# A change to a kernel

A Trainium2 kernel in Tile. Each change is traced through the code before it is run; then its result is given, and at the end why.

## The reference

~~~python
import numpy as np
import jax
import jax.numpy as jnp
def _softmax(x, axis=-1):
    return jax.nn.softmax(x, axis=axis)
def _gelu(x):
    return jax.nn.gelu(x, approximate=True)
def _silu(x):
    return jax.nn.silu(x)
def _sigmoid(x):
    return jax.nn.sigmoid(x)
def _layernorm(x, axis=-1, eps=1e-5):
    m = jnp.mean(x, axis=axis, keepdims=True)
    v = jnp.var(x, axis=axis, keepdims=True)
    return (x - m) / jnp.sqrt(v + eps)
def _scatter_add(tgt, idx, src, axis=0):
    return tgt.at[idx].add(src)
def _segment_sum(src, seg, n):
    return jax.ops.segment_sum(src, seg, n)
kernel_name = 'mk_adj_preln_d1_adj_256_f98fdc'
def setup_inputs(seed: int = 0):
    np.random.seed(seed)
    _w = jnp.asarray
    def _rec_inputs():
        import jax
        import jax.numpy as jnp
        _gk = jax.random.key(seed)
        x = -0.0005207 + 1.001 * jax.random.normal(jax.random.fold_in(_gk, 1), (3327, 256), jnp.float32)
        _a = jax.random.bernoulli(jax.random.fold_in(_gk, 2), 0.00120228, (3327, 3327))
        _a = jnp.logical_or(_a, jnp.eye(3327, dtype=bool))
        _af = _a.astype(jnp.float32)
        _af = _af * jax.random.uniform(jax.random.fold_in(_gk, 3), (3327, 3327), jnp.float32, 0.05, 1)
        adj = _af
        return x, adj
    x, adj = _rec_inputs()
    def _L0_gnn_setup():
        import jax, jax.numpy as jnp
        import numpy as np
        D_IN = 256
        D_ATTN = 64
        STEPS = 2
        TOP_P = 0.9
        TAU = 1.0
        LN_EPS = 1e-05
        N_NODES = 8192
        def _top_p_attention(X, W1, W2, W3):
            q = X @ W1.T @ W2.T
            k = X @ W3.T
            logits = q @ k.T / TAU
            probs = jax.nn.softmax(logits, axis=-1)
            idx = jnp.argsort(-probs, axis=-1)
            sp = jnp.take_along_axis(probs, idx, axis=-1)
            cs = jnp.cumsum(sp, axis=-1)
            keep_sorted = cs - sp < TOP_P
            rows = jnp.arange(probs.shape[0])[:, None]
            mask = jnp.zeros(probs.shape, dtype=bool).at[rows, idx].set(keep_sorted)
            A = probs * mask
            return A / jnp.maximum(A.sum(-1, keepdims=True), 1e-12)
        key = jax.random.key(seed)
        ks = jax.random.split(key, 8)
        N, d, da, steps = (N_NODES, D_IN, D_ATTN, STEPS)
        X = jax.random.normal(ks[0], (N, d), dtype=jnp.float32)
        S = jax.random.uniform(ks[1], (N, N), dtype=jnp.float32)
        W1 = jax.random.normal(ks[2], (da, d), dtype=jnp.float32) / np.sqrt(d)
        W2 = jax.random.normal(ks[3], (da, da), dtype=jnp.float32) / np.sqrt(da)
        W3 = jax.random.normal(ks[4], (da, d), dtype=jnp.float32) / np.sqrt(d)
        U1 = jax.random.normal(ks[5], (steps, d, d), dtype=jnp.float32) / np.sqrt(d)
        U2 = jax.random.normal(ks[6], (steps, d, d), dtype=jnp.float32) / np.sqrt(d)
        ln_g = jnp.ones((d,), dtype=jnp.float32)
        ln_b = jnp.zeros((d,), dtype=jnp.float32)
        return {'X': X, 'S': S, 'W1': W1, 'W2': W2, 'W3': W3, 'U1': U1, 'U2': U2, 'ln_g': ln_g, 'ln_b': ln_b}
    _L0_gnn_all = _L0_gnn_setup()
    _L0_gnn_in = {k: v for k, v in _L0_gnn_all.items() if k in ('W1', 'W2', 'W3', 'U1', 'U2', 'ln_g', 'ln_b', )}
    del _L0_gnn_all
    return {
        "x": x,
        "adj": adj,
        "L0_gnn_W1": _L0_gnn_in["W1"],
        "L0_gnn_W2": _L0_gnn_in["W2"],
        "L0_gnn_W3": _L0_gnn_in["W3"],
        "L0_gnn_U1": _L0_gnn_in["U1"],
        "L0_gnn_U2": _L0_gnn_in["U2"],
        "L0_gnn_ln_g": _L0_gnn_in["ln_g"],
        "L0_gnn_ln_b": _L0_gnn_in["ln_b"],
    }
def reference(x, adj, L0_gnn_W1, L0_gnn_W2, L0_gnn_W3, L0_gnn_U1, L0_gnn_U2, L0_gnn_ln_g, L0_gnn_ln_b):
    import jax
    import jax.numpy as jnp
    def _L0_gnn_ref(X, S, W1, W2, W3, U1, U2, ln_g, ln_b):
        import jax, jax.numpy as jnp
        import numpy as np
        D_IN = 256
        D_ATTN = 64
        STEPS = 2
        TOP_P = 0.9
        TAU = 1.0
        LN_EPS = 1e-05
        N_NODES = 8192
        def _top_p_attention(X, W1, W2, W3):
            q = X @ W1.T @ W2.T
            k = X @ W3.T
            logits = q @ k.T / TAU
            probs = jax.nn.softmax(logits, axis=-1)
            idx = jnp.argsort(-probs, axis=-1)
            sp = jnp.take_along_axis(probs, idx, axis=-1)
            cs = jnp.cumsum(sp, axis=-1)
            keep_sorted = cs - sp < TOP_P
            rows = jnp.arange(probs.shape[0])[:, None]
            mask = jnp.zeros(probs.shape, dtype=bool).at[rows, idx].set(keep_sorted)
            A = probs * mask
            return A / jnp.maximum(A.sum(-1, keepdims=True), 1e-12)
        N = X.shape[0]
        R = S + jnp.eye(N, dtype=X.dtype)
        R = R / R.sum(-1, keepdims=True)
        Z = jnp.zeros_like(X)
        Xf = X
        Xa = X
        for n in range(STEPS):
            A = _top_p_attention(Xa, W1, W2, W3)
            Xf = R @ Xf
            Xa = A @ Xa
            Z = Z + Xf @ U1[n].T + Xa @ U2[n].T
        h = X + Z
        mu = h.mean(-1, keepdims=True)
        var = jnp.mean((h - mu) ** 2, axis=-1, keepdims=True)
        return (h - mu) / jnp.sqrt(var + LN_EPS) * ln_g + ln_b
    h = jnp.maximum(_layernorm(x, axis=-1), 0.0)
    x = x + _L0_gnn_ref(h, adj, L0_gnn_W1, L0_gnn_W2, L0_gnn_W3, L0_gnn_U1, L0_gnn_U2, L0_gnn_ln_g, L0_gnn_ln_b)
    return x
~~~

## The kernel

This version passes the check below. Parts that the changes do not touch are left out, as marked.

~~~python
import math
from contextlib import ExitStack
import concourse.bass as bass
import concourse.tile as tile
from concourse import mybir
from concourse.masks import make_identity
from concourse._compat import with_exitstack
F32 = mybir.dt.float32
I32 = mybir.dt.int32
I16 = mybir.dt.int16
U8 = mybir.dt.uint8
AF = mybir.ActivationFunctionType
ALU = mybir.AluOpType
AX = mybir.AxisListType
PSUM = bass.MemoryType.PSUM
P = 128
N = 3327
D = 256
DA = 64
NT = (N + P - 1) // P
NP = NT * P
ND = D // P
# ... lines 23 to 42 left out
):
    nc = tc.nc
    const = ctx.enter_context(tc.tile_pool(name="const", bufs=1))
    nodes = ctx.enter_context(tc.tile_pool(name="nodes", bufs=1))
    epool = ctx.enter_context(tc.tile_pool(name="e", bufs=4))
    scan = ctx.enter_context(tc.tile_pool(name="scan", bufs=1))
    adjp = ctx.enter_context(tc.tile_pool(name="adjp", bufs=2))
    tpool = ctx.enter_context(tc.tile_pool(name="tpool", bufs=2))
    row = ctx.enter_context(tc.tile_pool(name="row", bufs=2))
    small = ctx.enter_context(tc.tile_pool(name="small", bufs=4))
    ps_l = ctx.enter_context(tc.tile_pool(name="ps_l", bufs=2, space=PSUM))
    ps_t = ctx.enter_context(tc.tile_pool(name="ps_t", bufs=2, space=PSUM))
    ps_a = ctx.enter_context(tc.tile_pool(name="ps_a", bufs=1, space=PSUM))
    ps_r = ctx.enter_context(tc.tile_pool(name="ps_r", bufs=1, space=PSUM))
    ps_m = ctx.enter_context(tc.tile_pool(name="ps_m", bufs=2, space=PSUM))
    x0 = nodes.tile([P, NT, D + 1], F32, tag="x0", name="x0")
    xf1 = nodes.tile([P, NT, D], F32, tag="xf1", name="xf1")
    xa1 = nodes.tile([P, NT, D + 1], F32, tag="xa1", name="xa1")
    kT = nodes.tile([DA, NP], F32, tag="kT", name="kT")
    rrs = nodes.tile([P, NT], F32, tag="rrs", name="rrs")
    for t0 in range(0, NT, 4):
        t1 = min(NT, t0 + 4)
        nc.sync.dma_start(
            x0[:, t0:t1, :D], x[t0 * P : t1 * P].rearrange("(t p) d -> p t d", p=P)
# ... lines 67 to 69 left out
    w1 = const.tile([P, ND, DA], F32, tag="w1", name="w1")
    w3 = const.tile([P, ND, DA], F32, tag="w3", name="w3")
# ... lines 72 to 75 left out
    u1 = const.tile([P, 2, ND, D], F32, tag="u1", name="u1")
    u2 = const.tile([P, 2, ND, D], F32, tag="u2", name="u2")
    gam = const.tile([P, D], F32, tag="gam", name="gam")
    bet = const.tile([P, D], F32, tag="bet", name="bet")
    for n in range(2):
        nc.scalar.dma_start(u1[:, n], u1t[n].rearrange("(c p) e -> p c e", p=P))
# ... lines 82 to 84 left out
    nc.gpsimd.memset(x0[:, :, D : D + 1], 1.0)
# ... lines 86 to 88 left out
    def mean_rstd(rows):
# ... lines 90 to 92 left out
        nc.vector.bn_stats(st, rows)
# ... lines 94 to 97 left out
    def transposed(rows):
        pt = ps_t.tile([P, 4, P], F32, tag="pt", name="pt")
        for c in range(ND):
            nc.tensor.transpose(pt[:, c, :], rows[:, c * P : (c + 1) * P], ident)
        xT = row.tile([P, ND, P], F32, tag="xT", name="xT", bufs=4)
        nc.scalar.copy(xT, pt[:, :ND, :])
        return xT
    def weights(xa, t, z):
        xT = transposed(xa[:, t, :D])
        pq = ps_m.tile([P, D], F32, tag="pm", name="pq")
        for c in range(ND):
            nc.tensor.matmul(pq[:DA, :P], w1[:, c, :], xT[:, c, :], start=c == 0, stop=c == ND - 1)
        q1 = row.tile([DA, P], F32, tag="q1", name="q1")
        nc.scalar.copy(q1, pq[:DA, :P])
        pq2 = ps_m.tile([P, D], F32, tag="pm", name="pq2")
        nc.tensor.matmul(pq2[:DA, :P], w2, q1, start=True, stop=True)
        qT = row.tile([DA, P], F32, tag="qT", name="qT")
        nc.scalar.copy(qT, pq2[:DA, :P])
        e = epool.tile([P, NP], F32, tag="e", name="e")
        for j in range(0, NP, 512):
            w = min(512, NP - j)
            pl = ps_l.tile([P, 512], F32, tag="pl", name="pl")
            nc.tensor.matmul(pl[:, :w], qT, kT[:, j : j + w], start=True, stop=True)
            nc.scalar.copy(e[:, j : j + w], pl[:, :w])
        bias = small.tile([P, 1], F32, tag="bias", name="bias")
        nc.vector.tensor_reduce(bias, e[:, :N], AX.X, ALU.max, negate=True)
        nc.vector.tensor_scalar(bias, bias, math.log(SCALE), None, ALU.add)
        nc.scalar.activation(e[:, :N], e[:, :N], AF.Exp, bias=bias, accum_out=z)
        nc.gpsimd.memset(e[:, N:NP], 0.0)
        return e
    def nucleus(es, z):
        n = len(es)
# ... lines 130 to 139 left out
        for k in range(BITS - 1, -1, -1):
            nc.vector.tensor_scalar(ncand, cand, -1.0, None, ALU.mult)
            for a in range(n):
                ja = scan.tile([P, NP], U8, tag="ja", name="ja")
                nc.scalar.activation(ja, es[a], AF.Relu, bias=ncand[:, a : a + 1],
                                     accum_out=over[:, a : a + 1])
                jv = scan.tile([P, NP], U8, tag="jv", name="jv")
                nc.vector.tensor_scalar(jv, es[a], cand[:, a : a + 1], None, ALU.is_ge, ALU.add,
# ... lines 148 to 158 left out
        for a in range(n):
            c = slice(a, a + 1)
            e = es[a]
            nc.vector.scalar_tensor_tensor(e, e, cand[:, c], e, ALU.is_ge, ALU.mult,
                                           accum_out=mass[:, c])
            eq = scan.tile([P, NP], U8, tag="jv", name="eq")
            nc.vector.tensor_scalar(eq, e, cand[:, c], None, ALU.is_equal)
            nth = scan.tile([P, NP], I16, tag="nth", name="nth")
            nc.vector.tensor_tensor_scan(nth, eq, eq, 0.0, ALU.add, ALU.max)
            nc.vector.tensor_sub(lim[:, c], thr[:, c], mass[:, c])
            nc.vector.scalar_tensor_tensor(lim[:, c], lim[:, c], rc[:, c], nth[:, NP - 1 : NP],
# ... lines 170 to 173 left out
    def attend(e, xa, dst):
        pa = ps_a.tile([P, D + 1], F32, tag="pa", name="pa")
        for j0 in range(0, NT, 4):
            w = min(4, NT - j0)
            pt = ps_t.tile([P, 4, P], F32, tag="pt", name="pt")
            for j in range(w):
                nc.tensor.transpose(pt[:, j, :], e[:, (j0 + j) * P : (j0 + j + 1) * P], ident)
            eT = tpool.tile([P, 4, P], F32, tag="eT", name="eT", bufs=3)
            nc.scalar.copy(eT[:, :w, :], pt[:, :w, :])
            for j in range(w):
                nc.tensor.matmul(pa, eT[:, j, :], xa[:, j0 + j, :],
                                 start=j0 + j == 0, stop=j0 + j == NT - 1)
        ra = small.tile([P, 1], F32, tag="ra", name="ra")
        nc.vector.reciprocal(ra, pa[:, D : D + 1])
        nc.scalar.mul(dst, pa[:, :D], ra)
    def diffuse(xf, t, w, dst):
        pr = ps_r.tile([P, D + 1], F32, tag="pr", name="pr")
        half = NT // 2
        for h in range(2):
            at = adjp.tile([P, half, P], F32, tag="at", name="at")
            nc.sync.dma_start(at, adj[t, :, h * half : (h + 1) * half, :])
            for j in range(half):
                jj = h * half + j
                nc.tensor.matmul(pr[:, :w], at[:, j, :], xf[:, jj, :w],
                                 start=jj == 0, stop=jj == NT - 1)
        if w > D:
            rs = small.tile([P, 1], F32, tag="rs", name="rs")
            nc.vector.tensor_scalar(rs, pr[:, D : D + 1], 1.0, None, ALU.add)
            nc.vector.reciprocal(rrs[:, t : t + 1], rs)
        nc.vector.tensor_tensor(dst, pr[:, :D], xf[:, t, :D], ALU.add)
        nc.gpsimd.tensor_scalar(dst, dst, rrs[:, t : t + 1], None, ALU.mult)
    for t in range(NT):
        mean, rstd = mean_rstd(x0[:, t, :D])
        nc.vector.tensor_scalar(x0[:, t, :D], x0[:, t, :D], mean, rstd, ALU.subtract, ALU.mult)
        nc.vector.tensor_scalar(x0[:, t, :D], x0[:, t, :D], 0.0, None, ALU.max)
    def finish(t, xf2, xa2):
        parts = (
            (transposed(xf1[:, t, :]), u1, 0),
            (transposed(xa1[:, t, :D]), u2, 0),
            (transposed(xf2), u1, 1),
            (transposed(xa2), u2, 1),
        )
        pz = ps_m.tile([P, D], F32, tag="pm", name="pz")
        for i, (xT, u, n) in enumerate(parts):
            for c in range(ND):
                nc.tensor.matmul(pz, xT[:, c, :], u[:, n, c, :],
                                 start=i == 0 and c == 0, stop=i == 3 and c == ND - 1)
        y = row.tile([P, D], F32, tag="y", name="y")
        nc.vector.tensor_tensor(y, pz, x0[:, t, :D], ALU.add)
# ... lines 223 to 232 left out
    for step in range(2):
        xa = (x0, xa1)[step]
        xf = (x0, xf1)[step]
        for t in range(NT):
            xT = transposed(xa[:, t, :D])
            pk = ps_m.tile([P, D], F32, tag="pm", name="pk")
            for c in range(ND):
                nc.tensor.matmul(pk[:DA, :P], w3[:, c, :], xT[:, c, :],
                                 start=c == 0, stop=c == ND - 1)
            nc.scalar.copy(kT[:, t * P : (t + 1) * P], pk[:DA, :P])
        def start(g):
            z = small.tile([P, 2], F32, tag="z", name="z")
            return z, [weights(xa, t, z[:, i : i + 1]) for i, t in enumerate(groups[g])]
        ready = start(0)
        for g, ts in enumerate(groups):
            z, es = ready
            if g + 1 < len(groups):
                ready = start(g + 1)
            xf2s = []
            for t in ts:
                if step == 0:
                    diffuse(xf, t, D + 1, xf1[:, t, :])
                else:
                    xf2s.append(row.tile([P, D], F32, tag="xf2", name="xf2"))
                    diffuse(xf, t, D, xf2s[-1])
            nucleus(es, z)
            for i, t in enumerate(ts):
                if step == 0:
                    attend(es[i], xa, xa1[:, t, :D])
                else:
                    xa2 = row.tile([P, D], F32, tag="xa2", name="xa2")
                    attend(es[i], xa, xa2)
                    finish(t, xf2s[i], xa2)
import itertools
BIG = 1.0e30
SEG = 168
NSEG = -(-NP // SEG)
ROUNDS = (5, 6)
PG = (0.72168716, 3.51308980, -3.48705157)
PK = (3.57528079, -2.54929187, 0.86603878)
OFFSET = (18.0, 14.0)
TOPK = 8 * max(ROUNDS)
LNY = 0.25 * math.log(0.72)
SQG, SQK = ((c[0], c[1] / (2 * c[0]), c[2] - c[1] ** 2 / (4 * c[0])) for c in (PG, PK))
# ... lines 277 to 283 stand in the diff
DIRECT = 4
LIST = 16
KT = DIRECT + 2
IN_ORDER = mybir.DependencyInfo(mybir.DependencyClass.NoSync, mybir.DependencyReason.DATA)
NONE = NP - 1
@with_exitstack
def guess_graph_layer(ctx, tc, x, adj, w1t, w2t, w3t, u1t, u2t, ln_g, ln_b, out, flag):
    nc = tc.nc
    const = ctx.enter_context(tc.tile_pool(name="const", bufs=1))
    nodes = ctx.enter_context(tc.tile_pool(name="nodes", bufs=1))
    scan = ctx.enter_context(tc.tile_pool(name="scan", bufs=1))
    adjp = ctx.enter_context(tc.tile_pool(name="adjp", bufs=3))
    tpool = ctx.enter_context(tc.tile_pool(name="tpool", bufs=3))
    row = ctx.enter_context(tc.tile_pool(name="row", bufs=1))
    dram = ctx.enter_context(tc.tile_pool(name="dram", bufs=1, space=bass.MemoryType.DRAM))
    small = ctx.enter_context(tc.tile_pool(name="small", bufs=4))
    ps_l = ctx.enter_context(tc.tile_pool(name="ps_l", bufs=2, space=PSUM))
    ps_t = ctx.enter_context(tc.tile_pool(name="ps_t", bufs=2, space=PSUM))
    ps_a = ctx.enter_context(tc.tile_pool(name="ps_a", bufs=1, space=PSUM))
    ps_r = ctx.enter_context(tc.tile_pool(name="ps_r", bufs=1, space=PSUM))
    V, G, S, PE = nc.vector, nc.gpsimd, nc.scalar, nc.tensor
    rows_of = lambda t: min(P, N - t * P)
    valid = lambda t: 0 <= t < NT
    S.preload_act_table_set("natural_log_exp_and_others")
    x0 = nodes.tile([P, NT, D], F32, tag="x0", name="x0")
    xw = nodes.tile([P, NT, D], F32, tag="xw", name="xw")
    keys = [nodes.tile([P, HALF, P], F32, tag=f"k{s}", name=f"k{s}") for s in range(2)]
    qry = nodes.tile([P, HALF, P], F32, tag="qry", name="qry")
    es = [nodes.tile([P, NP], F32, tag=f"e{k}", name=f"e{k}") for k in range(4)]
    es += [x0.rearrange("p t d -> p (t d)")[:, k * NP : (k + 1) * NP] for k in range(2)]
    rrs = nodes.tile([P, NT], F32, tag="rrs", name="rrs")
    for t0 in range(0, NT, 2):
        nc.sync.dma_start(
            x0[:, t0 : t0 + 2], x[t0 * P : (t0 + 2) * P].rearrange("(t p) d -> p t d", p=P)
        )
    ident = const.tile([P, P], F32, tag="ident", name="ident")
    make_identity(nc, ident)
    wk = const.tile([P, ND, 3 * DA], F32, tag="wk", name="wk")
    w1r = w1t.rearrange("(c p) a -> p c a", p=P)
    w3r = w3t.rearrange("(c p) a -> p c a", p=P)
    for k, src in enumerate((w3r, w1r, w3r)):
        nc.scalar.dma_start(wk[:, :, k * DA : (k + 1) * DA], src)
    w2d = const.tile([P, P], F32, tag="w2d", name="w2d")
    for h in range(2):
        for c in range(2):
            nc.scalar.dma_start(w2d[h * DA : (h + 1) * DA, c * DA : (c + 1) * DA], w2t)
    u1 = const.tile([P, ND, 2, D], F32, tag="u1", name="u1")
    u2 = const.tile([P, ND, 2, D], F32, tag="u2", name="u2")
    gam = const.tile([P, D], F32, tag="gam", name="gam")
    bet = const.tile([P, D], F32, tag="bet", name="bet")
    for n in range(2):
        nc.scalar.dma_start(u1[:, :, n], u1t[n].rearrange("(c p) e -> p c e", p=P))
    for n in range(2):
# ... lines 337 to 343 stand in the diff
    half = const.tile([P, 3], F32, tag="half", name="half")
    for k, c in enumerate((-0.5, 0.5, -1.0)):
        G.memset(half[:, k : k + 1], c)
    one = const.tile([P, 7], F32, tag="one", name="one")
    for k, c in enumerate((1.0, -1.0, 5.0e-4, SQG[1], SQK[1], math.log(10.0), LNY)):
        G.memset(one[:, k : k + 1], c)
    of_s = const.tile([P, 4], F32, tag="of_s", name="of_s")
    for k, c in enumerate((SQG[0], SQG[2], -SQK[0], -SQK[2])):
        G.memset(of_s[:, k : k + 1], c)
    ones = const.tile([P, 1], F32, tag="ones", name="ones")
    G.memset(ones, 1.0)
    fl = const.tile([P, 1], F32, tag="fl", name="fl")
    G.memset(fl, 0.0)
    gsum = const.tile([DA, 2, DA + 1], F32, tag="gsum", name="gsum")
    G.memset(gsum, 0.0)
    krs = const.tile([P, 2, DA + 1], F32, tag="krs", name="krs")
    G.memset(krs[:, :, DA : DA + 1], 1.0)
    upto = const.tile([P, P], F32, tag="upto", name="upto")
    G.memset(upto, 1.0)
    G.affine_select(upto, upto, pattern=[[1, P]], compare_op=ALU.is_gt, fill=0.0, base=0,
                    channel_multiplier=-1)
    place = const.tile([P, P], F32, tag="place", name="place")
    G.iota(place, pattern=[[1, P]], base=0, channel_multiplier=0, allow_small_or_imprecise_dtypes=True)
    part = const.tile([P, 1], F32, tag="part", name="part")
    G.iota(part, pattern=[[1, 1]], base=0, channel_multiplier=1, allow_small_or_imprecise_dtypes=True)
    back = const.tile([P, NT], F32, tag="back", name="back")
    G.iota(back, pattern=[[-1, NT]], base=NONE, channel_multiplier=-NT, allow_small_or_imprecise_dtypes=True)
    lists = const.tile([P, NT, LIST + 1], F32, tag="lists", name="lists")
    ends = const.tile([P, NT], F32, tag="ends", name="ends")
    over = const.tile([P, NT], F32, tag="over", name="over")
    index = const.tile([P, NT, DIRECT + 1], I32, tag="index", name="index")
    ax = dram.tile([NT, P, D], F32, tag="ax", name="ax")
    bx = dram.tile([P, NT, D + 1], F32, tag="bx", name="bx")
    vx = dram.tile([P, NT, D], F32, tag="vx", name="vx")
    sx = dram.tile([NT, P, D], F32, tag="sx", name="sx")
    cx = dram.tile([NT, P, KT * P], F32, tag="cx", name="cx")
    qm = const.tile([P, 2, 2 * DA + 2], F32, tag="qm", name="qm")
    rec = const.tile([P, 2, 4, NT], F32, tag="rec", name="rec")
    bb = const.tile([P, TOPK + 1], F32, tag="bb", name="bb")
    G.memset(bb[:, 0:1], 0.0)
    pw = ps_t.tile([P, 4, P], F32, tag="pt", name="pw")
    PE.transpose(pw[:, 0, :], w2d, ident)
    w2x = const.tile([P, P], F32, tag="w2x", name="w2x")
    S.copy(w2x, pw[:, 0, :])
    def spread_of(rows):
        st = small.tile([P, 6], F32, tag="bn", name="st")
        mv = small.tile([P, 2], F32, tag="mv", name="mv")
        V.bn_stats(st, rows)
        V.bn_aggr(mv, st)
        return mv
    def inverse(mv):
        rstd = small.tile([P, 1], F32, tag="rstd", name="rstd")
# ... lines 396 to 407 stand in the diff
        j, h = divmod(t, 2)
        pk = ps_t.tile([P, 4, P], F32, tag="pt", name="pk")
        for c in range(ND):
            PE.matmul(pk[:, 0, :], wk[:, c, h * DA : h * DA + P], xT[:, c, :], start=c == 0, stop=c == ND - 1)
        for c in range(ND):
            PE.matmul(pk[:, 1, :DA], xT[:, c, :], wk[:, c, :DA], start=c == 0, stop=c == ND - 1)
        lo, hi = slice(0, DA), slice(DA, P)
        kp, qp = ((lo, hi), (hi, lo))[h]
        kr = krs[:, t % 2, :]
        S.copy(kr[:, :DA], pk[:, 1, :DA])
        S.copy(keys[step][kp, j, :], pk[kp, 0, :])
        S.copy(qry[qp, j, :], pk[qp, 0, :])
        if t in UNCOUNTED[step]:
            return
        yield
        pg = ps_t.tile([P, 4, P], F32, tag="pt", name="pg")
        PE.matmul(pg[:DA, 0, : DA + 1], kr[:, :DA], kr, start=True, stop=True)
        gt = small.tile([DA, DA + 1], F32, tag="gt", name="gt", bufs=2)
        S.copy(gt, pg[:DA, 0, : DA + 1])
        G.tensor_tensor(gsum[:, step, :], gsum[:, step, :], gt, ALU.add)
    def moments(step):
        gs = small.tile([DA, DA + 1], F32, tag="gs", name="gs", bufs=1)
        n = sum(rows_of(t) for t in range(NT) if t not in UNCOUNTED[step])
        V.tensor_scalar(gs, gsum[:, step, :], 1.0 / n, None, ALU.mult)
        pq = ps_t.tile([P, 4, P], F32, tag="pt", name="pq")
        PE.matmul(pq[:, 0, : DA + 1], w2x[:DA, :], gs, start=True, stop=True)
        V.tensor_copy(qm[:, step, :DA], w2d[:, :DA])
        V.tensor_copy(qm[:, step, DA : 2 * DA + 1], pq[:, 0, : DA + 1])
        V.tensor_scalar(qm[:, step, 2 * DA + 1 :], pq[:, 0, DA : DA + 1], -1.0, None, ALU.mult)
    def project(step, t, queries=True, law=True):
        j, h = divmod(t, 2)
        qp = slice(DA, P) if h == 0 else slice(0, DA)
        pq = ps_t.tile([P, 4, P], F32, tag="pt", name="pq")
        pm = pq[:, 1:3, :].rearrange("p a b -> p (a b)")[:, : 2 * DA + 2]
        qT = ms = None
        if queries:
            PE.matmul(pq[:, 0, :], w2d[qp, :], qry[qp, j, :], start=True, stop=True)
        if law:
            PE.matmul(pm, qry[qp, j, :], qm[qp, step, :], start=True, stop=True)
        if queries:
            qT = tpool.tile([P, P], F32, tag="qT", name="qT", bufs=3)
            S.copy(qT, pq[:, 0, :])
        if not law:
            return qT, ms
        mq = small.tile([P, 2 * DA + 2], F32, tag="mq", name="mq", bufs=2)
        S.copy(mq, pm)
        ms = small.tile([P, 9], F32, tag="ms", name="ms")
        col = lambda k: ms[:, k : k + 1]
        V.scalar_tensor_tensor(mq[:, :DA], mq[:, :DA], 1.0, mq[:, DA : 2 * DA], ALU.mult, ALU.mult,
                               accum_out=col(0))
        m, nm = mq[:, 2 * DA : 2 * DA + 1], mq[:, 2 * DA + 1 :]
        G.tensor_scalar(col(1), m, nm, col(0), ALU.mult, ALU.add)
        G.tensor_tensor(col(2), col(1), half[:, 1:2], ALU.pow)
        G.tensor_scalar(ms[:, 3:7], of_s, col(2), 1.0e-4, ALU.mult, ALU.add)
        G.tensor_scalar(col(7), col(1), 0.5, m, ALU.mult, ALU.add)
        G.tensor_scalar(col(7), col(7), 0.25, LNY - 0.25 * math.log(0.1 / N), ALU.mult, ALU.add)
        G.tensor_scalar(col(8), col(1), m, col(4), ALU.add, ALU.add)
        return qT, ms
    def weights(step, t, live, known=True):
        r = dict(Z=rec[:, step, 3, t : t + 1])
        qT, r["ms"] = project(step, t, law=known)
        yield
        r["e"] = e = es[(2, 3, 0, 1, 4, 5)[t % 6] if step else t % 4]
        r["za"] = za = small.tile([P, CUT + 1], F32, tag="za", name="za")
        live[step, t] = r
        w = HALF * P
        wd = w // CUT
        for n in range(CUT):
            c = n * wd
            pl = ps_l.tile([P, 2, 512], F32, tag="pl", name="pl")
            for a in range(2):
                p = slice(a * DA, (a + 1) * DA)
                PE.matmul(pl[:, a, :wd], qT[p, :],
                          keys[step][p].rearrange("p a b -> p (a b)")[:, c : c + wd],
                          start=True, stop=True)
            if n < CUT - 1:
                S.activation(e.rearrange("p (a n) -> p a n", a=2)[:, :, c : c + wd], pl[:, :, :wd],
                             AF.Exp, accum_out=za[:, n : n + 1])
                yield
            else:
                S.activation(e.rearrange("p (a n) -> p a n", a=2)[:, :, c : w - 1], pl[:, :, : wd - 1],
                             AF.Exp, accum_out=za[:, n : n + 1])
                S.activation(e[:, w - 1 : w], pl[:, 0, wd - 1 : wd], AF.Exp, accum_out=za[:, n + 1 :])
    def guessed(r, g):
        r["col"] = col = lambda k: g[:, k : k + 1]
        ms = r["ms"]
        S.activation(r["za"], r["za"], AF.Copy, accum_out=r["Z"])
        S.activation(col(0), r["Z"], AF.Ln)
        S.activation(col(2), col(0), AF.Relu, scale=-0.25, bias=ms[:, 7:8])
        S.activation(col(2), col(2), AF.Exp, scale=-1.0, bias=con(6))
        S.activation(col(3), col(2), AF.Square, bias=con(3))
        S.activation(col(9), col(3), AF.Exp, scale=ms[:, 3:4], bias=ms[:, 8:9])
# ... lines 500 to 502 left out
    def through(e, f, guess, sign, total):
        ja = scan.tile([P, NP], U8, tag="ja", name="ja")
        S.activation(ja, e, f, bias=guess, scale=sign, accum_out=total)
    def measured_once(r):
        e, ms = r["e"], r["ms"]
        col = guessed(r, small.tile([P, 17], F32, tag="g", name="g"))
        S.activation(col(4), col(2), AF.Square, bias=con(4))
        S.activation(col(11), col(4), AF.Identity, scale=ms[:, 5:6], bias=ms[:, 6:7])
        S.activation(col(1), col(0), AF.Exp, scale=-1.0, bias=con(5))
        G.tensor_scalar(col(7), col(9), -0.5, None, ALU.mult)
        G.tensor_scalar(col(8), col(9), 0.5 * NP, None, ALU.mult)
# ... lines 514 to 516 left out
        yield
        oa = small.tile([P, 3], F32, tag="oa", name="oa")
        through(e, AF.Relu, col(9), -1.0, oa[:, 0:1])
        yield
        through(e, AF.Sign, col(12), 1.0, oa[:, 1:2])
        yield
        S.activation(col(3), oa[:, 0:1], AF.Identity, scale=-1.0, bias=col(8))
        S.activation(col(4), oa[:, 1:2], AF.Relu, scale=col(7), bias=col(3))
        S.activation(col(6), col(4), AF.Ln, scale=col(1), bias=con(2))
        S.activation(col(3), col(4), AF.Square, scale=col(1), bias=con(1))
        S.activation(col(3), col(3), AF.Ln, scale=0.5, bias=col(10))
        S.activation(col(3), col(3), AF.Identity, scale=-1.0, bias=col(6))
        S.activation(col(3), col(3), AF.Exp, scale=col(11))
        yield
        V.tensor_scalar(col(5), oa[:, 1:2], 31.0 - NP, BIG, ALU.is_lt, ALU.mult)
# ... lines 532 to 535 left out
    def measured_twice(r):
        e, ms = r["e"], r["ms"]
        col = guessed(r, small.tile([P, 18], F32, tag="g", name="g"))
        S.activation(col(1), col(0), AF.Exp, scale=-1.0, bias=con(5))
# ... lines 540 to 542 left out
        G.tensor_scalar(col(11), col(11), ms[:, 2:3], -1.0, ALU.mult, ALU.mult)
        G.tensor_scalar(col(5), col(1), OFFSET[1], None, ALU.mult)
        yield
        oa = small.tile([P, 3], F32, tag="oa", name="oa")
        through(e, AF.Relu, col(9), -1.0, oa[:, 0:1])
        yield
        through(e, AF.Sign, col(9), -1.0, oa[:, 1:2])
        yield
        V.tensor_scalar(col(3), oa[:, 1:2], float(NP), col(7), ALU.add, ALU.mult)
        V.tensor_scalar(col(4), col(3), oa[:, 0:1], 0.0, ALU.subtract, ALU.max)
        S.activation(col(6), col(4), AF.Ln, scale=col(1), bias=con(2))
        S.activation(col(6), col(6), AF.Exp, scale=col(11))
        S.activation(col(13), col(6), AF.Copy, scale=col(9))
# ... lines 556 to 558 left out
        yield
        through(e, AF.Sign, col(13), -1.0, oa[:, 2:3])
        yield
# ... lines 562 to 564 left out
        S.activation(col(2), d1, AF.Abs, scale=col(1), bias=con(1))
        S.activation(col(2), col(2), AF.Ln, scale=0.2, bias=col(10))
        S.activation(col(3), d1, AF.Ln, scale=col(1), bias=con(2))
        S.activation(col(2), col(2), AF.Identity, scale=-1.0, bias=col(3))
# ... lines 569 to 574 left out
        yield
        S.activation(col(3), col(2), AF.Exp, scale=col(11))
        yield
        V.tensor_scalar(col(6), oa[:, 2:3], NP - 61.0, BIG, ALU.is_gt, ALU.mult)
# ... lines 579 to 583 left out
    def settle(step, t, r):
# ... lines 585 to 588 left out
        w = scan.tile([P, NP], F32, tag="w", name="w")
        V.scalar_tensor_tensor(w, e, col(16), e, ALU.is_lt, ALU.mult, accum_out=d2)
        V.tensor_scalar(need, Z, -0.1, d2, ALU.mult, ALU.add)
        yield
        cand = small.tile([P, NSEG * 8], F32, tag="cand", name="cand", bufs=1)
        for s in range(NSEG):
            V.max(cand[:, 8 * s : 8 * s + 8], w[:, s * SEG : min(NP, (s + 1) * SEG)])
            if s in (NSEG // 2 - 1, NSEG - 1):
                yield
        at = lambda k: rec[:, step, k, t : t + 1]
        V.tensor_reduce(at(0), cand.rearrange("p (s k) -> p s k", k=8)[:, :, 7], AX.X, ALU.max)
        for k in range(ROUNDS[step]):
            b8 = bb[:, 1 + 8 * k : 9 + 8 * k]
# ... lines 602 to 604 left out
            if k == 2:
                yield
        b = bb[:, 1 : n + 1]
        cum = small.tile([P, TOPK], F32, tag="cum", name="cum", bufs=1)
        V.tensor_tensor_scan(cum[:, :n], bb[:, :n], bb[:, :n], 0.0, ALU.add, ALU.max)
# ... lines 610 to 613 left out
        yield
        r["ra"] = ra = small.tile([P, 1], F32, tag="ra", name="ra")
        V.scalar_tensor_tensor(e, e, at(1), e, ALU.is_ge, ALU.mult, accum_out=ra)
        V.reciprocal(ra, ra)
        yield
# ... lines 619 to 641 left out
    class Sums:
        def __init__(self, step, live, xa, ahead):
            self.step, self.live, self.xa, self.ahead = step, live, xa, ahead
            self.turned, self.eT, self.out = 0, {}, {}
        def turn(self, g, made):
            while self.turned <= min(g + self.ahead, PARTS * (made + 1) - 1):
                t, k = divmod(self.turned, PARTS)
                e, j0 = self.live[self.step, t]["e"], 4 * k
                w = min(4, NT - j0)
                pt = ps_t.tile([P, 4, P], F32, tag="pt", name="pt")
                for j in range(w):
                    PE.transpose(pt[:, j, :], e[:, (j0 + j) * P : (j0 + j + 1) * P], ident)
                eT = tpool.tile([P, 4, P], F32, tag="eT", name="eT", bufs=3)
                S.copy(eT[:, :w, :], pt[:, :w, :])
                self.eT[self.turned] = eT
                self.turned += 1
        def sum(self, g):
            t, k = divmod(g, PARTS)
            if k == 0:
                self.pa = ps_a.tile([P, 2 * D], F32, tag="pa", name="pa")[:, :D]
            eT = self.eT.pop(g)
            for c in range(4 * k, min(4 * k + 4, NT)):
                j = c % HALF * 2 + c // HALF
                PE.matmul(self.pa, eT[:, c - 4 * k, :], self.xa[:, j, :], start=c == 0, stop=c == NT - 1)
# ... lines 666 to 671 left out
            S.activation(dst[:n], self.pa[:n], AF.Copy, scale=self.live.pop((self.step, t))["ra"][:n])
            return t, dst
    def listed():
        for t in range(NT):
            fm = small.tile([P, NT], F32, tag="fm", name="fm", bufs=2)
            for j0 in range(0, NT, AD):
# ... lines 678 to 681 left out
                if j0 + n < NT:
                    yield
# ... lines 684 to 690 left out
            of = small.tile([P, LIST], F32, tag="of", name="of", bufs=2)
            V.tensor_scalar(of[:, DIRECT:], ls[:, DIRECT:LIST], 0.0, None, ALU.is_gt, ALU.add,
                            accum_out=over[:, t : t + 1])
            done.append(t)
            yield
    def packed(t):
        assert t in done
        ls, end, ov = lists[:, t, :], ends[:, t : t + 1], over[:, t : t + 1]
        pb = ps_t.tile([P, 4, P], F32, tag="pt", name="pb")
        PE.matmul(pb[:, 0, :1], upto, ov, start=True, stop=True)
        S.copy(ls[:, LIST:], pb[:, 0, :1])
        yield
        V.tensor_tensor(end, ls[:, LIST:], ov, ALU.add)
        ohs[t] = oh = small.tile([P, P], F32, tag="oh", name="oh", bufs=2)
        V.tensor_scalar(oh, place, end, None, ALU.is_lt)
        V.scalar_tensor_tensor(oh, place, ls[:, LIST:], oh, ALU.is_ge, ALU.mult)
    def gathered(t):
        oh = ohs.pop(t)
        ls, n = lists[:, t, :], LIST - DIRECT
        po = ps_t.tile([P, 4, P], F32, tag="pt", name="po")
        PE.matmul(po[:, 0, : n + 1], oh, ls[:, DIRECT:], start=True, stop=True)
        lo = small.tile([P, n + 1], F32, tag="lo", name="lo", bufs=2)
        S.copy(lo, po[:, 0, : n + 1])
        yield
        nth = small.tile([P, 1], F32, tag="nth", name="nth")
        V.tensor_scalar(nth, lo[:, n:], -1.0, part, ALU.mult, ALU.add)
        of = small.tile([P, LIST], F32, tag="of", name="of", bufs=2)
        V.scalar_tensor_tensor(of[:, :n], place[:, :n], nth, lo[:, :n], ALU.is_equal, ALU.mult, accum_out=nth)
        V.tensor_scalar(index[:, t, DIRECT:], nth, -1.0, float(NONE), ALU.mult, ALU.add)
        ac = adjp.tile([P, KT, P], F32, tag="ac", name="ac", bufs=2)
        nc.sync.dma_start(ac[:, KT - 1, :], adj[t, :, t, :])
        acs[t] = ac
        G.tensor_tensor(ac[:, KT - 1, :], ac[:, KT - 1, :], ident, ALU.add)
        rows = adj.rearrange("t p j r -> (t p j) r")
        for k in range(KT - 1):
            G.indirect_dma_start(out=ac[:, k, :], out_offset=None, in_=rows,
                                 in_offset=bass.IndirectOffsetOnAxis(ap=index[:, t, k : k + 1], axis=0),
                                 element_offset=t * P * NT * P)
        xgs[t] = fetched(bx, t, D + 1)
    def fetched(table, t, w):
        xg = adjp.tile([P, KT - 1, D + 1], F32, tag="xg", name="xg", bufs=2)
        rows = table.rearrange("p j d -> (p j) d")
        for k in range(KT - 1):
            G.indirect_dma_start(out=xg[:, k, :w], out_offset=None, in_=rows,
                                 in_offset=bass.IndirectOffsetOnAxis(ap=index[:, t, k : k + 1], axis=0))
        return xg
    def diffuse(ac, xg, own, w):
        pr = ps_r.tile([P, 2 * D], F32, tag="pr", name="pr")
        for k in range(KT):
            PE.matmul(pr[:, :w], ac[:, k, :], own if k == KT - 1 else xg[:, k, :w],
                      start=k == 0, stop=k == KT - 1)
            if k < KT - 1:
                yield
        return pr
    def first_end(t):
        aT = transposed(live.pop(("r", t)))
        yield
        pz = ps_r.tile([P, 2 * D], F32, tag="pr", name="pz")
        for c in range(ND):
            PE.matmul(pz, aT[:, c, :], u2[:, c].rearrange("p n d -> p (n d)"), start=c == 0, stop=c == ND - 1)
        S.copy(xw[:, t, :], pz[:, D:])
        sv = row.tile([P, D], F32, tag="sv", name="sv", bufs=2)
        V.tensor_tensor(sv, pz[:, :D], x0[:, t, :], ALU.add)
        nc.sync.dma_start(sx[t], sv)
        yield
        yield from prep(1, aT, t)
    def finish(t, y, xa2):
        V.tensor_tensor(y, y, xa2, ALU.add)
        mv = spread_of(y)
        yield
        xr = row.tile([P, D], F32, tag="xr", name="xr", bufs=1)
        nc.sync.dma_start(xr, x[t * P : (t + 1) * P])
        rstd = inverse(mv)
        yield
        V.tensor_scalar(y, y, mv[:, 0:1], rstd, ALU.subtract, ALU.mult)
        G.tensor_tensor(xr, xr, bet, ALU.add)
        G.tensor_tensor(y, y, gam, ALU.mult)
        G.tensor_tensor(y, y, xr, ALU.add)
        yield
        h = min(P, N - t * P)
        nc.sync.dma_start(out[t * P : t * P + h], y[:h])
    live, ohs, acs, xgs, done = {}, {}, {}, {}, []
    none = iter(())
# ... lines 774 to 787 stand in the diff
    for t in range(NT + 2):
        if t < NT:
            mv = spread_of(x0[:, t, :])
            rstd = inverse(mv)
            nm = small.tile([P, 1], F32, tag="nm", name="nm")
            G.tensor_scalar(nm, mv[:, 0:1], rstd, -1.0, ALU.mult, ALU.mult)
# ... lines 794 to 819 stand in the diff
        nc.sync.dma_start(*((own[:, :D], vx[:, t, :]) if step else (own, bx[:, t, :])))
        s1 = row.tile([P, D], F32, tag="s1", name="s1", bufs=4)
        nc.sync.dma_start(s1, (sx if step else ax)[t])
        a, w = acs.pop(t), D + 1 - step
        pr = yield from diffuse(a, xgs.pop(t), own[:, :w], w)
        if step == 0:
            nc.sync.dma_start(cx[t], a.rearrange("p k r -> p (k r)"))
        yield
        if step == 0:
            V.reciprocal(rr, pr[:, D : D + 1])
        V.scalar_tensor_tensor(s1, pr[:, :D], rr, s1, ALU.mult, ALU.add)
        if step == 0:
            nc.sync.dma_start(vx[:, t, :], s1)
        else:
            live["f", t] = s1
    def refetch(t):
        acs[t] = adjp.tile([P, KT, P], F32, tag="ac", name="ac", bufs=2)
        nc.sync.dma_start(acs[t].rearrange("p k r -> p (k r)"), cx[t])
# ... lines 838 to 851 stand in the diff
                for e in es[4:]:
                    G.memset(e[:, N:NP], 0.0)
            work.update(
                n=work["m"],
# ... lines 856 to 889 stand in the diff
                for t in range(3):
                    live[1, t]["ms"] = project(1, t, queries=False)[1]
    run(work["f"])
    prove(1)
    for engine in (PE.engine, S.engine, V.engine):
        queue = [i for i in trace[begin:] if i.engine == engine]
        for one_, next_ in zip(queue, queue[1:]):
            tc.add_manual_dep(next_, one_.name, IN_ORDER, reason="order of the text")
    pf = ps_t.tile([P, 4, P], F32, tag="pt", name="pf")
    PE.matmul(pf[:1, 0, :1], fl, ones, start=True, stop=True)
    V.tensor_copy(flag, pf[:1, 0, :1])
@with_exitstack
def tile_graph_layer(ctx, tc, *args):
    keep = ctx.enter_context(tc.tile_pool(name="keep", bufs=1))
    flag = keep.tile([1, 1], I32, tag="flag", name="flag")
    guess_graph_layer(tc, *args, flag)
    failed = tc.nc.values_load(flag[0:1, 0:1], min_val=0, max_val=1 << 20)
    with tc.If(failed > 0):
        search_graph_layer(tc, *args)
def kernel(x, adj, L0_gnn_W1, L0_gnn_W2, L0_gnn_W3, L0_gnn_U1, L0_gnn_U2, L0_gnn_ln_g, L0_gnn_ln_b):
    import numpy as np
    import concourse.bacc as bacc
    from concourse.bass_utils import run_bass_kernel_spmd
    xp = np.zeros((NP, D), np.float32)
    xp[:N] = np.asarray(x)
    ap = np.zeros((NP, NP), np.float32)
    ap[:N, :N] = np.asarray(adj)
    given = {
# ... lines 918 to 929 left out
    for name, a in given.items():
        a = np.ascontiguousarray(a)
        arrays[f"in_{name}"] = a
        args.append(nc.dram_tensor(f"in_{name}", a.shape, mybir.dt.from_np(a.dtype), kind="ExternalInput").ap())
    args.append(nc.dram_tensor("out_0", (N, D), F32, kind="ExternalOutput").ap())
# ... lines 935 to 938 left out
~~~

## The check

Each version is built for the chip and then run in the instruction-level simulator with its race detector on. The run must end, and the outputs must be finite and agree with the reference within bounds. A version can fail by a data race, a semaphore race, a deadlock, NaN or inf, wrong values, a read of memory that it has not written, or a refusal by the build. The simulator fills memory that was never written with NaN and refuses most reads of bytes that still belong to an earlier tile. Tile gives a tile its slot at its first write; tiles of one tag take their slots in the order in which the code first writes them, while other ready work may be reordered; a deadlock over slots is found when the kernel is built.

## Change 1, to the kernel above

~~~diff
--- before.py
+++ after.py
@@ -277,7 +277,7 @@
 HALF = NT // 2
 PARTS = -(-NT // 4)
 AHEAD = (1, 2)
-UNCOUNTED = ((), (NT - 1,))
+UNCOUNTED = ((NT - 2, NT - 1), (NT - 1,))
 EAGER = 4
 CUT = 4
 AD = 4
@@ -337,7 +337,7 @@
         nc.scalar.dma_start(u2[:, :, n], u2t[n].rearrange("(c p) e -> p c e", p=P))
     nc.scalar.dma_start(gam, ln_g.to_broadcast([P, D]))
     nc.scalar.dma_start(bet, ln_b.to_broadcast([P, D]))
-    uh = scan.tile([P, NP], F32, tag="w", name="uh")[:, : 4 * D + 2].rearrange("p (n d) -> p n d", n=2)
+    uh = es[3][:, : 4 * (2 * D + 1)].rearrange("p (n d) -> p n d", n=4)
     G.memset(uh[:, :, 2 * D :], 1.0)
     for e in es[:4]:
         G.memset(e[:, N:NP], 0.0)
@@ -396,12 +396,13 @@
         G.tensor_scalar(rstd, mv[:, 1:2], LN_EPS, None, ALU.add)
         G.tensor_tensor(rstd, rstd, half[:, :1], ALU.pow)
         return rstd
-    def transposed(rows, pt=None):
+    def transposed(rows, pt=None, xT=None):
         if pt is None:
             pt = ps_t.tile([P, 4, P], F32, tag="pt", name="pt")
         for c in range(ND):
             PE.transpose(pt[:, c, :], rows[:, c * P : (c + 1) * P], ident)
-        xT = tpool.tile([P, ND, P], F32, tag="xT", name="xT", bufs=2)
+        if xT is None:
+            xT = tpool.tile([P, ND, P], F32, tag="xT", name="xT", bufs=2)
         S.copy(xT, pt[:, :ND, :])
         return xT
     def prep(step, xT, t):
@@ -774,14 +775,19 @@
     def run(work, n=99):
         for _ in range(n):
             next(work, None)
-    def products(t, xT):
-        pz = (ps_a, ps_r)[t % 2].tile([P, 2 * D], F32, tag=("pa", "pr")[t % 2], name="pz")
-        for c in range(ND):
-            PE.matmul(pz, xT[:, c, :], u1[:, c].rearrange("p n d -> p (n d)"), start=c == 0, stop=c == ND - 1)
-        u = uh[:, t % 2, :]
-        V.tensor_copy(u[:, : 2 * D], pz)
-        nc.sync.dma_start(ax[t], u[:, :D])
-        nc.sync.dma_start(bx[:, t, :], u[:, D:])
+    hT = xw.rearrange("p t (c r) -> p t c r", r=P)
+    def products():
+        for t in range(NT):
+            pool, tag = ((ps_a, "pa"), (ps_r, "pr"))[t % 2]
+            pz = pool.tile([P, 2 * D], F32, tag=tag, name="pz")
+            for c in range(ND):
+                PE.matmul(pz, hT[:, t, c, :], u1[:, c].rearrange("p n d -> p (n d)"),
+                          start=c == 0, stop=c == ND - 1)
+            u = uh[:, t % 4, :]
+            (V.tensor_copy if t < NT // 2 else S.copy)(u[:, : 2 * D], pz)
+            nc.sync.dma_start(ax[t], u[:, :D])
+            nc.sync.dma_start(bx[:, t, :], u[:, D:])
+            yield
     lister = listed()
     begun = [weights(0, t, live, False) for t in range(3)]
     ready = []
@@ -794,26 +800,22 @@
             S.activation(x0[:, t, :], x0[:, t, :], AF.Relu, bias=nm, scale=rstd)
             pl = ps_l.tile([P, 2, 512], F32, tag="pl", name="pl")
             pt = pl.rearrange("p a (b r) -> p (a b) r", r=P)[:, :4, :]
-            xT = transposed(x0[:, t, :], pt)
-            ready.append((prep(0, xT, t), xT))
+            ready.append(prep(0, transposed(x0[:, t, :], pt, hT[:, t]), t))
         if 0 <= t - 1 < NT:
-            next(ready[t - 1][0])
-            products(t - 1, ready[t - 1][1])
+            next(ready[t - 1], None)
         if t >= 2:
-            next(ready[t - 2][0], None)
+            next(ready[t - 2], None)
         for n, t0 in enumerate((8, 14, 20)):
             if 0 <= t - t0 < 3:
                 run(begun[t - t0], 2 if n == 0 else 1)
         if t >= EAGER:
             run(lister, 1)
-    for w in begun:
-        run(w)
-    moments(0)
-    for t in range(3):
-        live[0, t]["ms"] = project(0, t, queries=False)[1]
-    for t in range(2):
-        run(packed(t))
-    run(gathered(0))
+        if t == NT:
+            moments(0)
+            for k in range(3):
+                live[0, k]["ms"] = project(0, k, queries=False)[1]
+    run(begun[0])
+    run(packed(0))
     def spread(step, t):
         rr = rrs[:, t : t + 1]
         own = row.tile([P, D + 1], F32, tag="own", name="own", bufs=2)
@@ -838,14 +840,16 @@
         xgs[t] = fetched(vx, t, D)
         yield
     PLAN = (("mdwsssa", "mdsssa", "ewpda", "wsda", "mpdea", "mwedga", "wmdegaa"),
-            ("cmwss", "cnmsg", "wwnfd", "mdsss", "mwdf", "mdf", "mwdf"))
+            ("cmwss", "cnms", "wwnfd", "mdsss", "mwdfg", "mdfg", "mwdf"))
     LATE = (1, 4)
     trace, begin = nc.cur_bb.bb.instructions, len(nc.cur_bb.bb.instructions)
-    begun = [weights(1, t, live, False) for t in range(3)]
+    product = products()
     work = dict(m=none, d=none, f=none)
     for step in range(2):
         sums = Sums(step, live, xw if step else x0, AHEAD[step])
         for i in range(-1, NT + 2):
+            if step == 0 and i == NT - 2:
+                begun = [weights(1, t, live, False) for t in range(3)]
             if step == 1 and i == -1:
                 run(begun[0])
                 prove(0)
@@ -856,34 +860,36 @@
                 c=work["d"],
                 d=settle(step, i, live[step, i]) if valid(i) else none,
                 m=measured(step, live[step, i + 1]) if valid(i + 1) else none,
-                s=spread(step, i + 1) if valid(i + 1) else none,
+                s=spread(step, i - 2 + 2 * step) if valid(i - 2 + 2 * step) else none,
                 w=weights(step, i + 2, live) if i > 0 and valid(i + 2) else none,
                 e=first_end(i - 2) if step == 0 and valid(i - 2) else none,
                 a=lister if step == 0 else none,
-                p=packed(i + 3) if step == 0 and valid(i + 3) else none,
-                g=none if not valid(i + 2) else refetch(i + 2) if step else gathered(i + 2),
+                p=packed(i + 1) if step == 0 and i >= 0 and valid(i + 1) else none,
+                g=none if not valid(i + 2 * step) else refetch(i + 2) if step else gathered(i),
+                b=none,
             )
-            if step == 0 and i >= NT - 2:
-                if i < NT + 1:
-                    work["w"] = itertools.islice(begun[i - NT + 2], CUT)
-                if i >= NT:
-                    work["g"] = refetch(i - NT)
+            if step == 0 and i >= NT - 2 and i < NT + 1:
+                work["w"] = itertools.islice(begun[i - NT + 2], CUT)
+            if i == -1:
+                work["w"] = itertools.chain(begun[1], begun[2])
+            if step == 0 and i < 1:
+                work["b"] = itertools.islice(product, -(-NT // 2))
             if step == 1 and i == -1:
-                work["w"] = itertools.chain(begun[1], begun[2])
+                work["g"] = itertools.chain(refetch(0), refetch(1))
             for k in range(PARTS):
                 g = PARTS * (i - 1) + k - LATE[step]
                 summing = valid(g // PARTS)
                 if summing:
                     sums.turn(g, min(i, NT - 1))
-                for c in PLAN[step][k]:
-                    next(work.get(c, none), None)
+                for c in "bb" + PLAN[step][k]:
+                    next(work[c], None)
                 if summing:
                     ended = sums.sum(g)
                     if ended and step == 0:
                         live["r", ended[0]] = ended[1]
                     elif ended:
                         work["f"] = finish(ended[0], live.pop(("f", ended[0])), ended[1])
-            for c in "cnwsepg" if step else "dmwsepg":
+            for c in "cnwsepgb" if step else "dmwsepgb":
                 run(work[c])
             if step == 0 and i == NT:
                 moments(1)
~~~

### Trace

1. Hunks in order.
- `UNCOUNTED[0]` becomes `(NT-2, NT-1)`.
- `uh` moves from the `scan` tile `w` into `es[3]`, with four parts of 513 columns.
- `transposed` takes an optional destination `xT`.
- `products` becomes a generator that reads `hT`, a view of `xw`. It uses PSUM tags `pa`/`pr` and writes `ax` and `bx`.
- The set-up loop takes in `moments(0)` and the three `project` calls. Only `begun[0]` and `packed(0)` run before the main loop.
- `PLAN` for step 1 moves `g` from part 1 to parts 4 and 5. The step 1 `begun` is made at i = NT-2.
- The main loop shifts `s`, `p` and `g`, adds `b`, and starts `refetch(0)` and `refetch(1)` at step 1, i = -1.

2. Sizes: NT = 26, NP = 3328, HALF = 13, PARTS = 7, wd = 1664/4 = 416. `uh` covers columns 0..2051 of `es[3]`, and the pad memset writes column 3327, so the two are disjoint. `u[:, D:]` is columns 256..512, 257 wide as in `bx`, and column 512 holds the 1.0 from `G.memset(uh[:, :, 2 * D :], 1.0)`. Each copy fills columns 0..511. The shapes agree.

3. Does `UNCOUNTED` break the set-up generators? `prep(0, ·, 24)` and `prep(0, ·, 25)` return before their yield, so a bare `next` would raise StopIteration. The new line is `next(ready[t - 1], None)`, which absorbs it.
At t = 25, `ready[23]` gets its second `next`, so `gsum` holds tiles 0..23 when `moments(0)` runs at t = 26. There n = 24·128 = 3072, which is consistent with those tiles. Keys and queries of tiles 24 and 25 are still written, before the `return`. The moments feed only the guess, and a failing flag leads to `search_graph_layer`. What `prove` tests is in lines left out.

4. Does `live[0, k]` exist at t = 26? `begun[k]` gets two nexts at t = 8, 9, 10, and the second sets `live[step, t] = r`. Chunk 0 (columns 0..415) needs j ≤ 3, tile 7, whose prep ran at t = 8. Chunk 1 ends at 831 (tile 13, ready at 14). Chunk 2 ends at 1247 (tile 19, ready at 20). Chunk 3 of `begun[0]` comes after the loop.

5. Who writes `hT` before products, and who overwrites it? `S.copy(xT, pt[:, :ND, :])` fills `hT[:, t]` for all 26 tiles in set-up. The next writer of `xw` is `first_end`'s `S.copy(xw[:, t, :], pz[:, D:])`, from i = 2 on. So each product t must come before `first_end(t)`; ending all products before i = 2 is enough for that.

6. Count of `b`: `itertools.islice(product, 13)` at i = -1 and i = 0. "bb" per part gives 14 nexts, so t = 0..12 go at i = -1 and t = 13..25 at i = 0; the thirteenth falls at part 6. `islice` takes no extra item. All products are traced before i = 1, where `weights(0, 3)` first touches `es[3]`; Tile orders those writes after the DMAs that read `uh`. `weights` writes columns 0..3326, so no product data remains.

7. `fetched(bx, t, D + 1)` may index any row, so all of `bx` must be written earlier in the text. `gathered(0)` runs its first half at i = 0, part 5, and its second half (with the DMAs) at part 6. In part 6 the letters are "bb" + "wmdegaa", so t = 25's `bx` DMA is traced before `g`. The margin is one part, but the order holds, and Tile has the write to wait on.

8. PSUM: each `pz` is one bank. The first sum tile in `ps_a` comes at i = 1 (g = 0 at part 1), and `ps_r` is next used at i = 2. In step 0, `s` issues six matmuls in parts 0 and 1 and the V read of `pr` in part 3. `e` takes `pr` at its second call, part 4. No later-in-text release is needed, so the text-order edges on PE, S and V form no cycle. ScalarE and VectorE may both read PSUM, and the output is fp32 SBUF.

9. Lists: `packed(i + 1)` asserts t in done. Each tile needs seven nexts of `lister`. Set-up gives 24, so tiles 0..2 are done. Each iteration gives 8, and before `p` at i there are 24 + 8(i+1) + 2, more than 7(i+2). `packed(0)` passes too. `oh` has two slots: `oh(i+1)` is written while `oh(i)` waits for `gathered(i)`, and `oh(i-1)` is already read.

10. `ac` and `xg`, two slots each, step 0: `spread(i-2)` reads in parts 0 and 1, and `gathered(i)` writes in part 6, reusing the slot of i-2. The `cx` DMA from that slot is traced before. The last is `spread(25)` at i = 27, inside range(-1, 28), so `vx` and `cx` are complete before step 1.

11. Step 1: the chain gives `refetch(0)` at part 4 and `refetch(1)` at part 5 of i = -1. At i = 0, `spread(0)` pops `acs[0]`. `s` has 2 + 1 + 3 = 6 calls by part 3, which covers all six matmuls, and `refetch(2)` takes the slot in part 4. The V read of `pr` comes in the closing `run`.
`live["f", t]` is popped at i = t + 2, part 3, after it was set at i = t. `s1` with four slots: `s1(i+1)` replaces `s1(i-3)`, whose `finish` made its last call at iteration i, part 2. It fits.

12. `begun`: at step 0, i = -1, the chain finishes `begun[1]` and `begun[2]`; `m` there needs only `live[0, 0]`, already complete. Step 1's list replaces it at i = 24, and `islice(..., CUT)` runs at i = 24..26, as the loop that sets `live[1, t]["ms"]` after `moments(1)` at 26 needs. Every letter in `work[c]` has a key: `f` from the start, `b`, `n`, `c` from the update.

13. Space does not grow: `uh` and `hT` lie in existing tiles, and tag `w` is still used by `settle`.

14. No fault was found. The riskiest new access is the gather from `bx` in `gathered(0)`, closed by "bb" standing before `PLAN[step][k]` in part 6 of i = 0. The remaining doubt lies in the unseen `prove` and list lines. Forecast: the version passes.

Verdict before the run: it passes the check (chance of passing: 86 in 100).

### Result

The version passed the check.

## Why change 1 passed

A near version produced NaN or inf:

~~~text
NonfiniteError: bx_186 has 257 nan elements, 0.78125% of the runs that the gather moves
~~~

From that version to this one:

~~~diff
--- before.py
+++ after.py
@@ -882,5 +882,5 @@
                 if summing:
                     sums.turn(g, min(i, NT - 1))
-                for c in PLAN[step][k] + "bb":
+                for c in "bb" + PLAN[step][k]:
                     next(work[c], None)
                 if summing:
~~~

It holds because every row of `bx` is written before the first gather reads any of them. The set-up no longer runs the products: `islice(product, -(-NT // 2))` allows 13 at i = -1 (tiles 0 to 12) and 13 at i = 0 (tiles 13 to 25). Two go per part, so the thirteenth of i = 0, tile 25, falls in part 6. `gathered(0)` takes its first call in part 5 and issues its DMAs, including `xgs[t] = fetched(bx, t, D + 1)`, in part 6. With `"bb" + PLAN[step][k]`, tile 25's `nc.sync.dma_start(bx[:, t, :], u[:, D:])` is traced ahead of that read, and Tile orders the read after it.

With `PLAN[step][k] + "bb"`, only 12 of the 13 had run when `g` came, so tile 25 of `bx` was unwritten and its write was traced after the gather. Tile takes dependencies from the code's order, so nothing made the gather wait. The message fits: 257 elements is one row of `D + 1`, and 0.78125% is 1/128, one of 128 gathered rows. That row is likely one of tile 25, such as row `NONE`, which is p = 127, j = 25; the message does not name it.

On a chip. No chip run of this version is shown, and a pass in the simulator leaves that open.

The trace in hindsight. The forecast was right. Step 7 decided it: it found the `bx` gather in part 6 of i = 0 and closed it by "bb" standing first, which is exactly what the near version swaps.

Step 7 is false in "The margin is one part": the thirteenth product and the gather both fall in part 6, so the margin is zero parts, only the order of letters inside it. Step 6's own count, "the thirteenth falls at part 6", says so.

The other steps' recounted figures agree with the printed code. Step 9's seven calls per tile and step 3's remark on `prove` rest partly on left-out lines; the pass settles those doubts for the checker.

To carry over. When a producer loop over all tiles is spread through a scheduled main loop, count its last call against the first data-dependent gather of the whole table, down to the order of calls within one part, because Tile orders a read only after writes traced before it.
